# A change to a kernel

A Trainium2 kernel in raw Bass. Each change is traced through the code before it is run; then its result is given, and at the end why.

## The inputs

From the reference program:

~~~python
kernel_name = 'mk_gnn_preln_d2_gnn_r64_6a6c5a'
~~~

The reference program's inputs, by name, type and shape:

~~~text
x: float32 [100000, 48]
src: int32 [25000]
dst: int32 [25000]
edge_attr_40: float32 [25000, 40]
edge_type_8: int32 [25000]
edge_weight: float32 [25000]
edge_weight1: float32 [25000, 1]
node_type_119: int32 [100000]
node_vec: float32 [100000]
L0_gnn_W1: float32 [48, 40]
L0_gnn_b1: float32 [48]
L0_gnn_W2: float32 [48, 48]
L0_gnn_b2: float32 [48]
L0_gnn_emb: float32 [119, 32]
L0_gnn_adaptW: float32 [32, 32]
L0_gnn_gamma: float32 [48]
L0_gnn_beta: float32 [48]
L1_gnn_weight1: float32 [8, 48, 48]
L1_gnn_weight2: float32 [8, 48, 48]
L1_gnn_bias1: float32 [48]
L1_gnn_bias2: float32 [48]
~~~

## The kernel

This version passes the check below. Parts that the changes do not touch are left out, as marked.

~~~python
from contextlib import ExitStack
import concourse.bass as bass
from concourse import mybir
import numpy as np
F32 = mybir.dt.float32
I32 = mybir.dt.int32
ALU = mybir.AluOpType
ACT = mybir.ActivationFunctionType
CONSTS = 13 * 16
AX_X = mybir.AxisListType.X
P = 128
N = 100000
E = 25000
H = 48
RAD = 40
NREL = 8
NTYPE = 119
GEMB = 32
CUTOFF = 6.0
EPS = 1e-5
TILES = 4
BE = TILES * P
NBLOCK = -(-E // BE)
NR = 16
NP = NBLOCK * P * NR
NULL = N
DUMP = NP - 2 * P
assert NULL < DUMP and NP >= N
TW = H + 2
AW = H + 1
G1 = 2 * TILES + NR
G2 = TILES + NR
KW = (G2 + TILES) * H
CW1 = NREL * H
KC = CW1 // P
OFF = -1.0e30
ADDS = 16 * TILES
HALF = 64
SLOTS = 4
ROUNDS = NBLOCK // SLOTS
LOOPS = NBLOCK // 2
assert NBLOCK == 2 * LOOPS + 1 == SLOTS * ROUNDS + 1 and CW1 == KC * P
def build(nc, table, edge_idx, edge_rows, edge_feat, dist, norm, rel, w1t, b1, w2b, embt, adaptt,
          gamma, beta, rw1, rb1, rw2, rb2, out):
    agg0 = nc.dram_tensor("agg0", [NP, AW], F32).ap()
    agg1 = nc.dram_tensor("agg1", [NP, H], F32).ap()
    kept = nc.dram_tensor("kept", [NBLOCK, P, KW], F32).ap()
    x_mid = nc.dram_tensor("x_mid", [NBLOCK, P, NR * H], F32).ap()
    table_chunks = table.rearrange("(c p r) w -> c p (r w)", p=P, r=NR)
    agg0_chunks = agg0.rearrange("(c p r) w -> c p (r w)", p=P, r=NR)
    agg1_chunks = agg1.rearrange("(c p r) w -> c p (r w)", p=P, r=NR)
    out_chunks = out.rearrange("(c p r) w -> c p (r w)", p=P, r=NR)
    with ExitStack() as ctx:
        def sb(name, shape, dt=F32):
            return ctx.enter_context(nc.sbuf_tensor(name, shape, dt))
        def sem(name):
            return ctx.enter_context(nc.semaphore(name))
        def pair_of(make, name, *args):
            return [make(f"{name}_{s}", *args) for s in range(2)]
        def slots_of(make, name, *args):
            return [make(f"{name}_{s}", *args) for s in range(SLOTS)]
        ident = sb("ident", [P, P])
        iota_type = sb("iota_type", [P, NTYPE])
        iota_rel = sb("iota_rel", [P, NREL])
        earlier = sb("earlier", [P, 2 * P])
        dump_id = sb("dump_id", [P, TILES // 2, 2])
        zeros = sb("zeros", [P, NR * AW])
        bias_rows = sb("bias_rows", [P, NR, H])
        half_pi = sb("half_pi", [P, 1])
        eps = sb("eps", [P, 1])
        w1t_sb = sb("w1t_sb", [RAD, H])
        b1_sb = sb("b1_sb", [P, 1])
        w2b_sb = sb("w2b_sb", [P, H])
        embt_sb = sb("embt_sb", [GEMB, NTYPE])
        adaptt_sb = sb("adaptt_sb", [GEMB, GEMB])
        ada = sb("ada", [GEMB, NTYPE])
        q_sb = sb("q_sb", [NTYPE, NTYPE])
        gamma_b = sb("gamma_b", [P, H])
        beta_b = sb("beta_b", [P, H])
        rb2_b = sb("rb2_b", [P, H])
        rw1_sb = sb("rw1_sb", [H + NREL, CW1])
        rw2_sb = sb("rw2_sb", [P, KC, HALF])
        dist_sb = sb("dist_sb", [P, NBLOCK * TILES])
        cw_a = sb("cw_a", [P, NBLOCK * TILES])
        cw_b = sb("cw_b", [P, NBLOCK * TILES])
        cw_all = sb("cw_all", [P, NBLOCK * TILES])
        idx = pair_of(sb, "idx", [P, 2 * TILES], I32)
        rows = pair_of(sb, "rows", [P, BE], I32)
        feat = pair_of(sb, "feat", [RAD, BE])
        nodes = pair_of(sb, "nodes", [P, G1, TW])
        once = pair_of(sb, "once", [P, TILES], I32)
        kept_out = pair_of(sb, "kept_out", [P, G2 + TILES, H])
        sums = pair_of(sb, "sums", [P, TILES, AW])
        stats = sb("stats", [P, G1, 6])
        mean2 = sb("mean2", [P, G1])
# ... lines 96 to 125 left out
        chunk_x = pair_of(sb, "chunk_x", [P, NR, TW])
        norm_all = sb("norm_all", [P, NBLOCK * TILES])
        rel_all = sb("rel_all", [P, NBLOCK * TILES], I32)
        dkey = pair_of(sb, "dkey", [P, TILES], I32)
        once1 = pair_of(sb, "once1", [P, TILES], I32)
# ... lines 131 to 152 left out
        ygam = sb("ygam", [P, G2, H])
        h2 = sb("h2", [P, TILES, H + NREL])
        h2n = sb("h2n", [P, TILES, H])
        h2_t = sb("h2_t", [H + NREL, BE])
        hid1 = sb("hid1", [P, KC, BE])
        msg1_t = sb("msg1_t", [P, BE // 2])
# ... lines 159 to 163 left out
        def psum(name, shape):
            return ctx.enter_context(nc.psum_tensor(name, shape, F32))
# ... lines 166 to 171 left out
        consts_in = sem("consts_in")
        rw1_in = sem("rw1_in")
        rb1_in = sem("rb1_in")
        agg0_set = sem("agg0_set")
        agg1_set = sem("agg1_set")
        idx_in = pair_of(sem, "idx_in")
# ... lines 178 to 193 left out
        S = {n: sem(n) for n in names1 + names2}
# ... lines 195 to 199 left out
        adds0_done = sem("adds0_done")
        adds1_done = sem("adds1_done")
        added1 = pair_of(sem, "added1")
        x_stored = pair_of(sem, "x_stored")
        last_in = slots_of(sem, "last_in")
        out_done = sem("out_done")
        x_beta_done = sem("x_beta_done")
        out_stored = slots_of(sem, "out_stored")
        pool_set = sem("pool_set")
        vec_set = sem("vec_set")
        act_set = sem("act_set")
        pe_set = sem("pe_set")
        sp_steps = sem("sp_steps")
        pool_steps = sem("pool_steps")
        act_steps = sem("act_steps")
        pe_steps = sem("pe_steps")
        def hold(eng, steps, semaphore, value):
            eng.wait_ge(semaphore, value)
            eng.sem_inc(steps, 1)
        def ready(b):
            return b + 3
        def free1(b):
            return b + 2
        def free2(b):
            return b + 1
        def run(eng, block_body):
            with eng.Fori(0, ROUNDS) as i:
                for s in range(SLOTS):
                    block_body(i, s)
            block_body(ROUNDS, 0)
        def skewed(eng, turn):
            turn(0, 0, True, False, False, False)
            turn(0, 1, True, True, False, False)
            turn(1, 0, True, True, True, False)
            turn(1, 1, True, True, True, True)
            with eng.Fori(2, LOOPS) as i:
                turn(i, 0, True, True, True, True)
                turn(i, 1, True, True, True, True)
            turn(LOOPS, 0, True, True, True, True)
            turn(LOOPS, 1, False, True, True, True)
            turn(LOOPS + 1, 0, False, False, True, True)
            turn(LOOPS + 1, 1, False, False, False, True)
        def place(t):
            return (t % 2) * 2 + t // 2
        ps_hidden = [ps_h, ps_k[1]]
        def gate_rows(t):
            return (ps_m, ps_k[0])[t // 2][:, t % 2 * H:(t % 2 + 1) * H]
        blk = ctx.enter_context(nc.Block())
        @blk.sync
        def _(sp):
            def bc(a, n):
                return a.rearrange("(o n) -> o n", o=1).to_broadcast([P, n])
            def flat(a):
                return a.rearrange("o p w -> (o p) w")
            def stage1_early(i, s):
                b = i * 2 + s
                hold(sp, sp_steps, S["h1_done"], free2(b))
                sp.dma_start(feat[s][:, :], edge_feat[bass.ds(b, 1)].rearrange("o f e -> (o f) e")).then_inc(feat_in[s], 16)
                hold(sp, sp_steps, S["stats_done"], free2(b))
                hold(sp, sp_steps, S["same_done"], free2(b))
                hold(sp, sp_steps, S["once_done"], free2(b))
                sp.dma_start(idx[s][:, :], flat(edge_idx[bass.ds(b, 1)])).then_inc(idx_in[s], 16)
                sp.dma_start(rows[s][:, :], edge_rows[bass.ds(b, 1), BE:2 * BE].to_broadcast([P, BE])).then_inc(rows_in[s], 16)
            def stage1_late(i, s):
                b = i * 2 + s
                hold(sp, sp_steps, S["msg_done"], free2(b))
                hold(sp, sp_steps, S["hid_done"], free2(b))
                sp.dma_start(nodes[s][:, 2 * TILES:G1, :].rearrange("p r w -> p (r w)"),
                             flat(table_chunks[bass.ds(b, 1)])).then_inc(chunk_in[s], 16)
            def stage1_store(i, s):
                b = i * 2 + s
                sp.dma_start(flat(agg1_chunks[bass.ds(b, 1)]), bias_rows[:, :, :].rearrange("p r w -> p (r w)")).then_inc(agg1_set, 16)
                hold(sp, sp_steps, S["kept_done"], ready(b))
                sp.dma_start(flat(kept[bass.ds(b, 1)]), kept_out[s][:, :, :].rearrange("p r w -> p (r w)")).then_inc(kept_stored[s], 16)
            sp.dma_start(adaptt_sb[:, :], adaptt).then_inc(consts_in, 16)
            sp.dma_start(embt_sb[:, :], embt).then_inc(consts_in, 16)
            sp.dma_start(dist_sb[:, :], dist).then_inc(consts_in, 16)
            sp.dma_start(w1t_sb[:, :], w1t).then_inc(consts_in, 16)
            for h in (0, HALF):
                sp.dma_start(b1_sb[h:h + H, :], b1.rearrange("(n o) -> n o", o=1)).then_inc(consts_in, 16)
                sp.dma_start(w2b_sb[h:h + H + 1, :], w2b).then_inc(consts_in, 16)
            sp.dma_start(gamma_b[:, :], bc(gamma, H)).then_inc(consts_in, 16)
            sp.dma_start(beta_b[:, :], bc(beta, H)).then_inc(consts_in, 16)
            sp.dma_start(rb2_b[:, :], bc(rb2, H)).then_inc(consts_in, 16)
            sp.dma_start(norm_all[:, :], norm).then_inc(consts_in, 16)
            sp.dma_start(rel_all[:, :], rel).then_inc(consts_in, 16)
            sp.wait_ge(vec_set, 3)
            for s in range(2):
                stage1_early(0, s)
                stage1_late(0, s)
            stage1_early(1, 0)
            stage1_late(1, 0)
            stage1_early(1, 1)
            stage1_store(0, 0)
            stage1_late(1, 1)
            with sp.Fori(2, LOOPS) as i:
                stage1_early(i, 0)
                stage1_store(i - 2, 1)
                stage1_late(i, 0)
                stage1_early(i, 1)
                stage1_store(i - 1, 0)
                stage1_late(i, 1)
            stage1_early(LOOPS, 0)
            stage1_store(LOOPS - 2, 1)
            stage1_late(LOOPS, 0)
            stage1_store(LOOPS - 1, 0)
            stage1_store(LOOPS - 1, 1)
            stage1_store(LOOPS, 0)
            sp.wait_ge(kept_stored[0], 16 * (LOOPS + 1))
            sp.wait_ge(kept_stored[1], 16 * LOOPS)
            sp.wait_ge(added0[0], ADDS * (LOOPS + 1))
            sp.wait_ge(added0[1], ADDS * LOOPS)
            def stage2_idx(i, s):
                b = i * 2 + s
                hold(sp, sp_steps, S["tot_done"], free2(b))
                sp.dma_start(idx[s][:, :], flat(edge_idx[bass.ds(b, 1)])).then_inc(idx2_in[s], 16)
            def stage2_rows(i, s):
                b = i * 2 + s
                hold(sp, sp_steps, S["same1_done"], free2(b))
                hold(sp, sp_steps, S["once1_done"], free2(b))
                sp.dma_start(rows[s][:, :], edge_rows[bass.ds(b, 1), 0:BE].to_broadcast([P, BE])).then_inc(rows2_in[s], 16)
                sp.dma_start(dkey[s][:, :], flat(edge_idx[bass.ds(b, 1), :, 0:TILES])).then_inc(rows2_in[s], 16)
            def stage2_chunk(i, s, first):
                b = i * 2 + s
                hold(sp, sp_steps, S["x2_done"], free2(b))
                if not first:
                    hold(sp, sp_steps, x_stored[s], i * 16)
                sp.dma_start(agg_in[s][:, TILES:G2, :].rearrange("p r w -> p (r w)"),
                             flat(agg0_chunks[bass.ds(b, 1)])).then_inc(agg_chunk_in[s], 16)
                sp.dma_start(kept_in[s][:, :, :].rearrange("p r w -> p (r w)"), flat(kept[bass.ds(b, 1)])).then_inc(kept_got[s], 16)
                sp.dma_start(chunk_x[s][:, :, :].rearrange("p r w -> p (r w)"), flat(table_chunks[bass.ds(b, 1)])).then_inc(kept_got[s], 16)
            def stage2_store(i, s):
                b = i * 2 + s
                hold(sp, sp_steps, S["x2_done"], ready(b))
                sp.dma_start(flat(x_mid[bass.ds(b, 1)]), x2[s][:, TILES:G2, :].rearrange("p r w -> p (r w)")).then_inc(x_stored[s], 16)
            for s in range(2):
                stage2_idx(0, s)
                stage2_chunk(0, s, True)
            with sp.Fori(0, LOOPS - 1) as i:
                for s in range(2):
                    stage2_idx(i + 1, s)
                    stage2_rows(i, s)
                    stage2_store(i, s)
                    stage2_chunk(i + 1, s, False)
            stage2_idx(LOOPS, 0)
            stage2_rows(LOOPS - 1, 0)
            stage2_store(LOOPS - 1, 0)
# ... lines 347 to 354 left out
            sp.wait_ge(added1[1], ADDS * LOOPS)
            def stage3_loads(i, s, first):
                b = i * SLOTS + s
                if not first:
                    hold(sp, sp_steps, out_done, b - SLOTS + 3)
                    hold(sp, sp_steps, out_stored[s], i * 16)
                sp.dma_start(agg_last[s][:, :], flat(agg1_chunks[bass.ds(b, 1)])).then_inc(last_in[s], 16)
                sp.dma_start(x_last[s][:, :], flat(x_mid[bass.ds(b, 1)])).then_inc(last_in[s], 16)
            for s in range(SLOTS):
                stage3_loads(0, s, True)
            with sp.Fori(1, ROUNDS) as i:
                for s in range(SLOTS):
                    stage3_loads(i, s, False)
            stage3_loads(ROUNDS, 0, False)
            for s in range(SLOTS):
                sp.wait_ge(out_stored[s], 16 * (ROUNDS + (s == 0)))
        @blk.gpsimd
        def _(pool):
            nc.gpsimd.memset(zeros[:, :], 0.0).then_inc(pool_set, 1)
            nc.gpsimd.memset(ident[:, :], 0.0).then_inc(pool_set, 1)
            nc.gpsimd.memset(earlier[:, :], 1.0).then_inc(pool_set, 1)
            nc.gpsimd.memset(rw1_sb[:, :], OFF).then_inc(pool_set, 1)
            nc.gpsimd.memset(gate_in[0][:, :], 1.0).then_inc(pool_set, 1)
            nc.gpsimd.memset(gate_in[1][:, :], 1.0).then_inc(pool_set, 1)
            nc.gpsimd.memset(rw2_sb[:, :, :], 0.0).then_inc(pool_set, 1)
            nc.gpsimd.memset(half_pi[:, :], float(np.pi / 2)).then_inc(pool_set, 1)
            nc.gpsimd.memset(eps[:, :], EPS).then_inc(pool_set, 1)
            nc.gpsimd.iota(iota_type[:, :], pattern=[[1, NTYPE]], base=0, channel_multiplier=0,
                           allow_small_or_imprecise_dtypes=True).then_inc(pool_set, 1)
            nc.gpsimd.iota(iota_rel[:, :], pattern=[[1, NREL]], base=0, channel_multiplier=0,
                           allow_small_or_imprecise_dtypes=True).then_inc(pool_set, 1)
            nc.gpsimd.iota(dump_id[:, :, :], pattern=[[0, TILES // 2], [P, 2]], base=DUMP, channel_multiplier=1,
                           allow_small_or_imprecise_dtypes=True).then_inc(pool_set, 1)
            pool.wait_ge(pool_set, 12)
            nc.gpsimd.affine_select(out=ident[:, :], in_=ident[:, :], compare_op=ALU.not_equal, fill=1.0, base=0,
                                    pattern=[[-1, P]], channel_multiplier=1).then_inc(pool_set, 1)
            nc.gpsimd.affine_select(out=earlier[:, P:2 * P], in_=earlier[:, P:2 * P], compare_op=ALU.is_gt, fill=0.0,
                                    base=0, pattern=[[-1, P]], channel_multiplier=1).then_inc(pool_set, 1)
            pool.sem_inc(adds0_done, 2)
            pool.sem_inc(adds1_done, 2)
            def was_added0(i, s):
                hold(pool, adds0_done, added0[s], (i + 1) * ADDS)
            def was_added1(i, s):
                hold(pool, adds1_done, added1[s], (i + 1) * ADDS)
            def gather_ends(i, s, half):
                b = i * 2 + s
                if half == 0:
                    hold(pool, pool_steps, idx_in[s], (i + 1) * 16)
                    hold(pool, pool_steps, S["hid_ends_done"], free2(b))
                    hold(pool, pool_steps, S["zdst_done"], free2(b))
                else:
                    hold(pool, pool_steps, S["msg_done"], free2(b))
                for t in range((1 - half) * TILES, (2 - half) * TILES):
                    pool.indirect_dma_start(nodes[s][:, t, :], None, table,
                                            bass.IndirectOffsetOnAxis(ap=idx[s][:, t:t + 1], axis=0)).then_inc(ends_in[s], 16)
            def add0(i, s, q):
                b = i * 2 + s
                if q == 0:
                    hold(pool, pool_steps, S["once_done"], ready(b))
                    hold(pool, pool_steps, S["sums_copied"], ready(b))
                else:
                    hold(pool, pool_steps, added0[s], i * ADDS + 32 * q)
                for t in (2 * q, 2 * q + 1):
                    pool.indirect_dma_start(agg0, bass.IndirectOffsetOnAxis(ap=once[s][:, t:t + 1], axis=0),
                                            sums[s][:, t, :], None, compute_op=ALU.add).then_inc(added0[s], 16)
            for s in range(2):
                gather_ends(0, s, 0)
                gather_ends(0, s, 1)
            gather_ends(1, 0, 0)
            pool.wait_ge(agg0_set, 16 * NBLOCK)
            add0(0, 0, 0)
            gather_ends(1, 0, 1)
            add0(0, 0, 1)
            with pool.Fori(1, LOOPS) as i:
                gather_ends(i, 1, 0)
                was_added0(i - 1, 0)
                add0(i - 1, 1, 0)
                gather_ends(i, 1, 1)
                add0(i - 1, 1, 1)
                gather_ends(i + 1, 0, 0)
                was_added0(i - 1, 1)
                add0(i, 0, 0)
                gather_ends(i + 1, 0, 1)
                add0(i, 0, 1)
            was_added0(LOOPS - 1, 0)
            add0(LOOPS - 1, 1, 0)
            add0(LOOPS - 1, 1, 1)
            was_added0(LOOPS - 1, 1)
            add0(LOOPS, 0, 0)
            add0(LOOPS, 0, 1)
            pool.wait_ge(added0[0], ADDS * (LOOPS + 1))
            def gather_agg0(i, s):
                b = i * 2 + s
                hold(pool, pool_steps, idx2_in[s], (i + 1) * 16)
                hold(pool, pool_steps, S["ydiv_done"], free2(b))
                for t in range(TILES):
                    pool.indirect_dma_start(agg_in[s][:, t, :], None, agg0,
                                            bass.IndirectOffsetOnAxis(ap=idx[s][:, TILES + t:TILES + t + 1], axis=0)).then_inc(agg_ends_in[s], 16)
            def add1(i, s):
                b = i * 2 + s
                hold(pool, pool_steps, S["once1_done"], ready(b))
                hold(pool, pool_steps, S["sums1_copied"], ready(b))
                for q in range(TILES // 2):
                    if q:
                        hold(pool, pool_steps, added1[s], i * ADDS + 32 * q)
                    for t in (2 * q, 2 * q + 1):
                        pool.indirect_dma_start(agg1, bass.IndirectOffsetOnAxis(ap=once1[s][:, t:t + 1], axis=0),
                                                sums1[s][:, t, :], None, compute_op=ALU.add).then_inc(added1[s], 16)
            for i, s in ((0, 0), (0, 1), (1, 0), (1, 1), (2, 0)):
                gather_agg0(i, s)
            pool.wait_ge(agg1_set, 16 * NBLOCK)
            gather_agg0(2, 1)
            add1(0, 0)
            gather_agg0(3, 0)
            was_added1(0, 0)
            add1(0, 1)
            with pool.Fori(2, LOOPS - 1) as i:
                gather_agg0(i + 1, 1)
                was_added1(i - 2, 1)
                add1(i - 1, 0)
                gather_agg0(i + 2, 0)
                was_added1(i - 1, 0)
                add1(i - 1, 1)
            was_added1(LOOPS - 3, 1)
            add1(LOOPS - 2, 0)
            for i, s in ((LOOPS - 2, 1), (LOOPS - 1, 0), (LOOPS - 1, 1), (LOOPS, 0)):
# ... lines 481 to 484 left out
        def _(pe):
# ... lines 486 to 491 left out
            nc.tensor.matmul(ps_q[0:NTYPE, 0:NTYPE], embt_sb[:, :], ada[:, :], start=True, stop=True).then_inc(pe_set, 1)
            pe.wait_ge(pool_set, 14)
            pe.wait_ge(vec_set, 2)
            def h1(i, s):
                b = i * 2 + s
                hold(pe, pe_steps, feat_in[s], (i + 1) * 16)
                hold(pe, pe_steps, S["gate_in_done"], free2(b))
                for h in range(2):
                    last = nc.tensor.matmul(ps_hidden[s][HALF * h:HALF * h + H, 0:BE // 2], w1t_sb[:, :],
                                            feat[s][:, h * (BE // 2):(h + 1) * (BE // 2)], start=True, stop=True)
                last.then_inc(S["h1_done"], 1)
            def sums_of_pairs(s, width, m, at):
                for q in range(TILES // 2):
                    a = 2 * q
                    nc.tensor.matmul(ps_s[:, a * width:(a + 1) * width], same_a[s][:, q, :], m[:, at(a), :], start=True, stop=False)
                    nc.tensor.matmul(ps_s[:, a * width:(a + 1) * width], same_b[s][:, q, 0:P], m[:, at(a + 1), :], start=False, stop=True)
                    last = nc.tensor.matmul(ps_s[:, (a + 1) * width:(a + 2) * width], same_b[s][:, q, P:2 * P], m[:, at(a + 1), :],
                                            start=True, stop=True)
                return last
            def stage1(i, s):
                b = i * 2 + s
                hold(pe, pe_steps, S["onehot_done"], ready(b))
                hold(pe, pe_steps, S["onehot_copied"], free1(b))
                for t in range(TILES):
                    last = nc.tensor.transpose(ps_t[0:NTYPE, t * P:(t + 1) * P], onehot[:, t, :], ident[:, :])
                last.then_inc(S["onehot_t_done"], 1)
                hold(pe, pe_steps, S["onehot_copied"], ready(b))
                hold(pe, pe_steps, S["logit_done"], free1(b))
                for t in range(TILES):
                    last = nc.tensor.matmul(ps_q[:, t * NTYPE:(t + 1) * NTYPE], onehot_t[:, t, :], q_sb[:, :], start=True, stop=True)
                last.then_inc(S["q_done"], 1)
                hold(pe, pe_steps, S["gate_in_done"], ready(b))
                hold(pe, pe_steps, S["msg_done"], free1(b))
                for t in range(TILES):
                    h = HALF * (t // 2)
                    last = nc.tensor.matmul(gate_rows(t), gate_in[s][h:h + H + 1, t % 2 * P:(t % 2 + 1) * P],
                                            w2b_sb[h:h + H + 1, :], start=True, stop=True)
                last.then_inc(S["gate_done"], 1)
                hold(pe, pe_steps, S["same_done"], ready(b))
                hold(pe, pe_steps, S["msg_done"], ready(b))
                hold(pe, pe_steps, S["sums_copied"], free1(b))
                sums_of_pairs(s, AW, msg, lambda t: t).then_inc(S["sums_done"], 1)
            h1(0, 0)
            h1(0, 1)
            with pe.Fori(0, LOOPS - 1) as i:
                stage1(i, 0)
                stage1(i, 1)
                h1(i + 1, 0)
                h1(i + 1, 1)
            stage1(LOOPS - 1, 0)
            stage1(LOOPS - 1, 1)
            h1(LOOPS, 0)
            stage1(LOOPS, 0)
            pe.wait_ge(rw1_in, 32)
            pe.wait_ge(rb1_in, 16 * NREL)
            def stage2(i, s, y, e, d, f):
                b = i * 2 + s
                if e:
                    hold(pe, pe_steps, S["rel_done"], ready(b - 1))
                    hold(pe, pe_steps, S["h2_done"], ready(b - 1))
                    hold(pe, pe_steps, S["h2t_copied"], free1(b - 1))
                    for t in range(TILES):
                        last = nc.tensor.transpose(ps_t[0:H + NREL, t * P:(t + 1) * P], h2[:, t, :], ident[:, :])
                    last.then_inc(S["h2t_done"], 1)
                if d:
                    hold(pe, pe_steps, S["m1_copied"], ready(b - 2))
                    hold(pe, pe_steps, S["msg1_done"], free1(b - 2))
                    for t in range(TILES // 2):
                        last = nc.tensor.transpose(ps_q[:, t * P:(t + 1) * P], msg1_t[:, t * P:(t + 1) * P], ident[:, :])
                    last.then_inc(S["m1t_done"], 1)
                if f:
                    hold(pe, pe_steps, S["same1_done"], ready(b - 3))
                    hold(pe, pe_steps, S["msg1_done"], ready(b - 3))
                    hold(pe, pe_steps, S["sums1_copied"], free1(b - 3))
                    sums_of_pairs(1 - s, H, msg1[1 - s], place).then_inc(S["sums1_done"], 1)
                if e:
                    hold(pe, pe_steps, S["h2t_copied"], ready(b - 1))
                    for k in range(KC):
                        hold(pe, pe_steps, S[f"relu{k}_done"], free1(b - 1))
                        nc.tensor.matmul(ps_k[k][:, :], rw1_sb[:, k * P:(k + 1) * P], h2_t[:, :],
                                         start=True, stop=True).then_inc(S[f"k{k}_done"], 1)
                if e:
                    hold(pe, pe_steps, S["m1_copied"], free1(b - 1))
                    for k in range(KC):
                        hold(pe, pe_steps, S[f"relu{k}_done"], ready(b - 1))
                        for h in range(2):
                            last = nc.tensor.matmul(ps_m[HALF * h:HALF * (h + 1), 0:BE // 2], rw2_sb[:, k, :],
                                                    hid1[:, k, h * (BE // 2):(h + 1) * (BE // 2)], start=(k == 0), stop=(k == KC - 1))
                    last.then_inc(S["m1_done"], 1)
            skewed(pe, stage2)
        @blk.scalar
        def _(act):
            for n in ("onehot_copied", "gate_in_done", "std_done", "hid_ends_done", "hid_done", "sums_copied", "ysq_done",
                      "ystd_done", "esq_done", "estd_done", "h2_done", "h2t_copied", "relu0_done", "relu1_done",
                      "relu2_done", "m1_copied", "sums1_copied"):
                act.sem_inc(S[n], 2)
            act.wait_ge(pool_set, 12)
            with act.Fori(0, NBLOCK) as c:
                act.dma_start(agg0_chunks[bass.ds(c, 1)].rearrange("o p w -> (o p) w"), zeros[:, :]).then_inc(agg0_set, 16)
            act.dma_start(rw1_sb[0:H, :], rw1).then_inc(rw1_in, 16)
            act.dma_start(rw2_sb[:, :, 0:H], rw2.rearrange("(k p) h -> p k h", p=P)).then_inc(rw1_in, 16)
            for r in range(NREL):
                act.dma_start(rw1_sb[H + r:H + r + 1, r * H:(r + 1) * H], rb1.rearrange("(o n) -> o n", o=1)).then_inc(rb1_in, 16)
            act.wait_ge(vec_set, 4)
            nc.scalar.activation(cw_b[:, :], cw_a[:, :], ACT.Sin, bias=half_pi[:, :], scale=-float(np.pi) / CUTOFF).then_inc(act_set, 1)
            def gate_hidden(i, s):
                b = i * 2 + s
                hold(act, act_steps, S["h1_done"], ready(b))
                hold(act, act_steps, S["gate_done"], free2(b))
                for h in (0, HALF):
                    last = nc.scalar.activation(gate_in[s][h:h + H, :], ps_hidden[s][h:h + H, 0:BE // 2], ACT.Silu,
                                                bias=b1_sb[h:h + H, :], scale=1.0)
                last.then_inc(S["gate_in_done"], 1)
            def turned_and_std(i, s):
                b = i * 2 + s
                hold(act, act_steps, S["onehot_t_done"], ready(b))
                hold(act, act_steps, S["q_done"], free1(b))
                nc.scalar.copy(onehot_t[:, :, :].rearrange("p t e -> p (t e)"), ps_t[0:NTYPE, :]).then_inc(S["onehot_copied"], 1)
                hold(act, act_steps, S["var_done"], ready(b))
                hold(act, act_steps, S["rstd_done"], free1(b))
                nc.scalar.activation(std[:, :], var[:, :], ACT.Sqrt, bias=eps[:, :], scale=1.0 / H).then_inc(S["std_done"], 1)
            def hidden_and_sums(i, s):
                b = i * 2 + s
                hold(act, act_steps, S["kept_done"], free2(b))
                hold(act, act_steps, S["shift_done"], ready(b))
                for r in range(G2):
                    at = r + TILES
                    row = nc.scalar.activation(hid[s][:, r, :], nodes[s][:, at, 0:H], ACT.Relu, bias=shift[s][:, at:at + 1],
                                               scale=rstd[s][:, at:at + 1], accum_out=hsum[s][:, r:r + 1])
                    if r == TILES - 1:
                        row.then_inc(S["hid_ends_done"], 1)
                row.then_inc(S["hid_done"], 1)
                hold(act, act_steps, adds0_done, free2(b))
                hold(act, act_steps, S["sums_done"], ready(b))
                nc.scalar.copy(sums[s][:, :, :].rearrange("p t w -> p (t w)"), ps_s[:, 0:TILES * AW]).then_inc(S["sums_copied"], 1)
            act.wait_ge(consts_in, CONSTS)
            turned_and_std(0, 0)
            with act.Fori(0, LOOPS) as i:
                gate_hidden(i, 0)
                gate_hidden(i, 1)
                hidden_and_sums(i, 0)
                turned_and_std(i, 1)
                hidden_and_sums(i, 1)
                turned_and_std(i + 1, 0)
            gate_hidden(LOOPS, 0)
            hidden_and_sums(LOOPS, 0)
            def stage2(i, s, y, e, d, f):
                b = i * 2 + s
                if e:
                    hold(act, act_steps, S["ecen_done"], ready(b - 1))
                    hold(act, act_steps, S["evar_done"], free1(b - 1))
                    nc.scalar.activation(sq[:, :, :], cen[:, :, :], ACT.Square).then_inc(S["esq_done"], 1)
                if y:
                    hold(act, act_steps, S["ycen_done"], ready(b))
                    hold(act, act_steps, S["yvar_done"], free1(b))
                    nc.scalar.activation(ysq[:, :, :], ycen2[:, :, :], ACT.Square).then_inc(S["ysq_done"], 1)
                if d:
# ... lines 649 to 662 left out
                if e:
# ... lines 664 to 667 left out
                    hold(act, act_steps, S["k2_done"], free1(b - 1))
                    nc.scalar.copy(h2_t[:, :], ps_t[0:H + NREL, :]).then_inc(S["h2t_copied"], 1)
                if f:
                    hold(act, act_steps, adds1_done, free2(b - 3))
# ... lines 672 to 679 left out
            def stage3(i, s):
                b = i * SLOTS + s
                hold(act, act_steps, out_done, ready(b))
                act.dma_start(out_chunks[bass.ds(b, 1)].rearrange("o p w -> (o p) w"), out_sb[s][:, :]).then_inc(out_stored[s], 16)
            run(act, stage3)
        @blk.vector
        def _(dve):
# ... lines 687 to 694 left out
            V = nc.vector
            def cols(a, n):
                return a.unsqueeze(2).to_broadcast([P, a.shape[1], n])
            def each(a, n):
                return a.unsqueeze(1).to_broadcast([P, n, a.shape[1]])
# ... lines 700 to 714 left out
            dve.wait_ge(act_set, 5)
            dve.wait_ge(pool_set, 14)
            def same_node(s, keys):
                for q in range(TILES // 2):
                    a = 2 * q
                    V.tensor_scalar(same_a[s][:, q, :], rows[s][:, a * P:(a + 1) * P], keys[:, a:a + 1], None, ALU.is_equal)
                    last = V.tensor_scalar(same_b[s][:, q, :], rows[s][:, a * P:(a + 2) * P],
                                           keys[:, a + 1:a + 2], None, ALU.is_equal)
                return last
            def count_ahead(s, keys, work, counts):
                for t in range(TILES):
                    a = t - t % 2
                    n = P * (1 + t % 2)
                    last = V.scalar_tensor_tensor(out=work[:, t, 0:n], in0=rows[s][:, a * P:a * P + n], scalar=keys[:, t:t + 1],
                                                  in1=earlier[:, 2 * P - n:2 * P], op0=ALU.is_equal, op1=ALU.mult,
                                                  accum_out=counts[:, t:t + 1])
                return last
            dump = dump_id[:, :, :].rearrange("p q a -> p (q a)")
            def keep_hidden(i, s):
                b = i * 2 + s
                dve.wait_ge(S["hid_done"], ready(b))
                V.tensor_scalar(hmean[:, :], hsum[s][:, :], -1.0 / H, None, ALU.mult).then_inc(S["hmean_done"], 1)
                dve.wait_ge(S["hmean_done"], ready(b))
                V.tensor_tensor(kept_out[s][:, 0:G2, :], hid[s][:, :, :], cols(hmean[:, :], H), ALU.add).then_inc(S["kept_done"], 1)
            def stage1(i, s, behind, first):
                b = i * 2 + s
                keys = idx[s][:, TILES:2 * TILES]
# ... lines 742 to 747 left out
                for r in range(G1):
                    last = V.bn_stats(stats[:, r, :], nodes[s][:, r, 0:H])
                last.then_inc(S["stats_done"], 1)
                dve.wait_ge(S["stats_done"], ready(b))
                def of(n):
                    return stats[:, :, n:n + 1].rearrange("p r o -> p (r o)")
# ... lines 754 to 769 left out
                node_w = nodes[s][:, 0:TILES, H:H + 1].rearrange("p t o -> p (t o)")
                V.tensor_tensor(coef[:, :], node_w, cw_all[:, bass.ds(b * TILES, TILES)], ALU.mult).then_inc(S["coef_done"], 1)
                dve.wait_ge(S["turned_done"], ready(b))
                dve.wait_ge(adds0_done, free2(b))
# ... lines 774 to 777 left out
                V.scalar_tensor_tensor(out=shift[s][:, :], in0=mean2[:, :], scalar=-0.5, in1=rstd[s][:, :], op0=ALU.mult,
                                       op1=ALU.mult).then_inc(S["shift_done"], 1)
                if not first:
                    dve.wait_ge(kept_stored[s], i * 16)
                V.tensor_tensor(kept_out[s][:, G2:G2 + TILES, :], nodes[s][:, TILES:2 * TILES, 0:H], each(beta_b[:, :], TILES), ALU.add)
                dve.wait_ge(S["shift_done"], ready(b))
                for t in range(TILES):
                    last = V.tensor_scalar(zdst[:, t, :], nodes[s][:, t, 0:H], rstd[s][:, t:t + 1], shift[s][:, t:t + 1],
                                           ALU.mult, ALU.add)
                last.then_inc(S["zdst_done"], 1)
                if behind:
                    keep_hidden(i + s - 1, 1 - s)
# ... lines 790 to 794 left out
                for t in range(TILES):
                    last = V.scalar_tensor_tensor(out=junk_q[:, t, :], in0=iota_type[:, :],
                                                  scalar=nodes[s][:, t, H + 1:H + 2].bitcast(I32),
                                                  in1=ps_q[:, t * NTYPE:(t + 1) * NTYPE], op0=ALU.is_equal, op1=ALU.mult,
                                                  accum_out=logit[:, t:t + 1])
                last.then_inc(S["logit_done"], 1)
                dve.wait_ge(S["logit_done"], ready(b))
                dve.wait_ge(S["hdst_done"], ready(b))
                dve.wait_ge(S["gate_done"], ready(b))
                for t in range(TILES):
                    last = V.scalar_tensor_tensor(out=msg_raw[:, t, :], in0=gate_rows(t), scalar=logit[:, t:t + 1],
                                                  in1=hdst[:, t, :], op0=ALU.add, op1=ALU.mult, accum_out=msum[:, t:t + 1])
                last.then_inc(S["raw_done"], 1)
                dve.wait_ge(S["raw_done"], ready(b))
                V.tensor_scalar(mmean[:, :], msum[:, :], -1.0 / H, None, ALU.mult).then_inc(S["mmean_done"], 1)
# ... lines 810 to 814 left out
            stage1(0, 1, True, True)
            with dve.Fori(1, LOOPS) as i:
                stage1(i, 0, True, False)
                stage1(i, 1, True, False)
            stage1(LOOPS, 0, True, False)
            keep_hidden(LOOPS, 0)
            def stage2(i, s, y, e, d, f):
# ... lines 822 to 838 left out
                if e:
                    dve.wait_ge(S["emean_done"], ready(b - 1))
                    V.tensor_tensor(cen[:, :, :], x2[1 - s][:, 0:TILES, :], cols(nmean[:, :], H), ALU.add).then_inc(S["ecen_done"], 1)
                    dve.wait_ge(S["h2t_done"], free1(b - 1))
                    V.tensor_tensor(h2[:, :, H:H + NREL], each(iota_rel[:, :], TILES),
                                    rel_all[:, bass.ds((b - 1) * TILES, TILES)].unsqueeze(2).to_broadcast([P, TILES, NREL]),
                                    ALU.is_equal).then_inc(S["rel_done"], 1)
                if y:
# ... lines 847 to 878 left out
                if d:
# ... lines 880 to 884 left out
                    V.tensor_tensor(msg1[s][:, :, :], ps_q[:, 0:2 * P].rearrange("p (t h) -> p t h", t=TILES)[:, :, 0:H],
                                    cols(norm_all[:, bass.ds((b - 2) * TILES, TILES)], H), ALU.mult).then_inc(S["msg1_done"], 1)
                if y:
                    dve.wait_ge(S["ynrm_done"], ready(b))
# ... lines 889 to 893 left out
            def stage3(i, s):
                b = i * SLOTS + s
                dve.wait_ge(last_in[s], (i + 1) * 32)
                V.tensor_tensor(x_beta[s % 2][:, :, :], x_last[s][:, :].rearrange("p (r h) -> p r h", r=NR), each(beta_b[:, :], NR),
                                ALU.add).then_inc(x_beta_done, 1)
                dve.wait_ge(x_beta_done, ready(b))
                V.scalar_tensor_tensor(out=out_sb[s][:, :], in0=agg_last[s][:, :], scalar=0.0,
                                       in1=x_beta[s % 2][:, :, :].rearrange("p r h -> p (r h)"),
                                       op0=ALU.max, op1=ALU.add).then_inc(out_done, 1)
            run(dve, stage3)
def kernel(**inputs):
    import concourse.bacc as bacc
    from concourse.bass_utils import run_bass_kernel_spmd
    a = {k: np.asarray(v) for k, v in inputs.items()}
    ep = NBLOCK * BE
    def edges(v, fill=0):
        full = np.full((ep,), fill, v.dtype)
        full[:E] = v.reshape(-1)
        return full.reshape(NBLOCK, TILES, P)
    def columns(v):
        return v.transpose(0, 2, 1)
    src, dst = edges(a["src"], NULL), edges(a["dst"], NULL)
    table = np.zeros((NP, TW), np.float32)
    table[:N, :H] = a["x"]
    table[:N, H] = a["node_vec"]
    table[:N, H + 1] = a["node_type_119"].astype(np.int32).view(np.float32)
    feat = np.zeros((ep, RAD), np.float32)
    feat[:E] = a["edge_attr_40"]
    arrays = {
        "table": table,
        "edge_idx": np.concatenate([columns(dst), columns(src)], 2),
        "edge_rows": np.concatenate([dst.reshape(NBLOCK, BE), src.reshape(NBLOCK, BE)], 1),
        "edge_feat": feat.reshape(NBLOCK, BE, RAD).transpose(0, 2, 1),
        "dist": columns(edges(a["edge_weight"])).transpose(1, 0, 2).reshape(P, NBLOCK * TILES),
        "norm": columns(edges(a["edge_weight1"]))[:, :, [0, 2, 1, 3]].transpose(1, 0, 2).reshape(P, NBLOCK * TILES),
        "rel": columns(edges(a["edge_type_8"])).transpose(1, 0, 2).reshape(P, NBLOCK * TILES),
        "w1t": a["L0_gnn_W1"].T,
        "b1": a["L0_gnn_b1"],
# ... lines 932 to 935 left out
        "beta": a["L0_gnn_beta"],
        "rw1": a["L1_gnn_weight1"].transpose(1, 0, 2).reshape(H, CW1),
        "rb1": a["L1_gnn_bias1"],
        "rw2": a["L1_gnn_weight2"].reshape(CW1, H),
        "rb2": a["L1_gnn_bias2"],
    }
    nc = bacc.Bacc("TRN2", target_bir_lowering=False, num_devices=1)
    given, aps = {}, []
    for name, v in arrays.items():
        v = np.ascontiguousarray(v)
        given[f"in_{name}"] = v
        aps.append(nc.dram_tensor(f"in_{name}", v.shape, mybir.dt.from_np(v.dtype), kind="ExternalInput").ap())
    out = nc.dram_tensor("out_0", (NP, H), F32, kind="ExternalOutput").ap()
# ... lines 949 to 952 left out
~~~

## The check

Each version is built for the chip and then run in the instruction-level simulator with its race detector on. The run must end, and the outputs must be finite and agree with the reference within bounds. A version can fail by a data race, a semaphore race, a deadlock, NaN or inf, wrong values, a read of memory that it has not written, or a refusal by the build. The simulator fills memory that was never written with NaN and refuses most reads of bytes that still belong to an earlier tile.

## Change 1, to the kernel above

~~~diff
--- before.py
+++ after.py
@@ -38,6 +38,8 @@
 HALF = 64
 SLOTS = 4
 ROUNDS = NBLOCK // SLOTS
+ZEROS_ACT = NBLOCK // 3
+ZEROS_MID = NBLOCK * 3 // 4
 LOOPS = NBLOCK // 2
 assert NBLOCK == 2 * LOOPS + 1 == SLOTS * ROUNDS + 1 and CW1 == KC * P
 def build(nc, table, edge_idx, edge_rows, edge_feat, dist, norm, rel, w1t, b1, w2b, embt, adaptt,
@@ -251,6 +253,10 @@
                 return a.rearrange("(o n) -> o n", o=1).to_broadcast([P, n])
             def flat(a):
                 return a.rearrange("o p w -> (o p) w")
+            def zero_chunks(first, last):
+                sp.wait_ge(pool_set, 1)
+                with sp.Fori(first, last) as c:
+                    sp.dma_start(flat(agg0_chunks[bass.ds(c, 1)]), zeros[:, :]).then_inc(agg0_set, 16)
             def stage1_early(i, s):
                 b = i * 2 + s
                 hold(sp, sp_steps, S["h1_done"], free2(b))
@@ -271,6 +277,7 @@
                 sp.dma_start(flat(agg1_chunks[bass.ds(b, 1)]), bias_rows[:, :, :].rearrange("p r w -> p (r w)")).then_inc(agg1_set, 16)
                 hold(sp, sp_steps, S["kept_done"], ready(b))
                 sp.dma_start(flat(kept[bass.ds(b, 1)]), kept_out[s][:, :, :].rearrange("p r w -> p (r w)")).then_inc(kept_stored[s], 16)
+            stage1_early(0, 0)
             sp.dma_start(adaptt_sb[:, :], adaptt).then_inc(consts_in, 16)
             sp.dma_start(embt_sb[:, :], embt).then_inc(consts_in, 16)
             sp.dma_start(dist_sb[:, :], dist).then_inc(consts_in, 16)
@@ -283,13 +290,20 @@
             sp.dma_start(rb2_b[:, :], bc(rb2, H)).then_inc(consts_in, 16)
             sp.dma_start(norm_all[:, :], norm).then_inc(consts_in, 16)
             sp.dma_start(rel_all[:, :], rel).then_inc(consts_in, 16)
+            stage1_late(0, 0)
+            stage1_early(0, 1)
+            stage1_late(0, 1)
+            zero_chunks(ZEROS_ACT, ZEROS_MID)
+            stage1_early(1, 0)
+            zero_chunks(ZEROS_MID, NBLOCK)
+            stage1_late(1, 0)
+            sp.wait_ge(pool_set, 12)
+            sp.dma_start(rw1_sb[0:H, :], rw1).then_inc(rw1_in, 16)
+            sp.dma_start(rw2_sb[:, :, 0:H], rw2.rearrange("(k p) h -> p k h", p=P)).then_inc(rw1_in, 16)
+            for r in range(NREL):
+                sp.dma_start(rw1_sb[H + r:H + r + 1, r * H:(r + 1) * H], rb1.rearrange("(o n) -> o n", o=1)).then_inc(rb1_in, 16)
+            stage1_early(1, 1)
             sp.wait_ge(vec_set, 3)
-            for s in range(2):
-                stage1_early(0, s)
-                stage1_late(0, s)
-            stage1_early(1, 0)
-            stage1_late(1, 0)
-            stage1_early(1, 1)
             stage1_store(0, 0)
             stage1_late(1, 1)
             with sp.Fori(2, LOOPS) as i:
@@ -421,9 +435,9 @@
                 gather_ends(0, s, 0)
                 gather_ends(0, s, 1)
             gather_ends(1, 0, 0)
+            gather_ends(1, 0, 1)
             pool.wait_ge(agg0_set, 16 * NBLOCK)
             add0(0, 0, 0)
-            gather_ends(1, 0, 1)
             add0(0, 0, 1)
             with pool.Fori(1, LOOPS) as i:
                 gather_ends(i, 1, 0)
@@ -585,13 +599,9 @@
                       "ystd_done", "esq_done", "estd_done", "h2_done", "h2t_copied", "relu0_done", "relu1_done",
                       "relu2_done", "m1_copied", "sums1_copied"):
                 act.sem_inc(S[n], 2)
-            act.wait_ge(pool_set, 12)
-            with act.Fori(0, NBLOCK) as c:
+            act.wait_ge(pool_set, 1)
+            with act.Fori(0, ZEROS_ACT) as c:
                 act.dma_start(agg0_chunks[bass.ds(c, 1)].rearrange("o p w -> (o p) w"), zeros[:, :]).then_inc(agg0_set, 16)
-            act.dma_start(rw1_sb[0:H, :], rw1).then_inc(rw1_in, 16)
-            act.dma_start(rw2_sb[:, :, 0:H], rw2.rearrange("(k p) h -> p k h", p=P)).then_inc(rw1_in, 16)
-            for r in range(NREL):
-                act.dma_start(rw1_sb[H + r:H + r + 1, r * H:(r + 1) * H], rb1.rearrange("(o n) -> o n", o=1)).then_inc(rb1_in, 16)
             act.wait_ge(vec_set, 4)
             nc.scalar.activation(cw_b[:, :], cw_a[:, :], ACT.Sin, bias=half_pi[:, :], scale=-float(np.pi) / CUTOFF).then_inc(act_set, 1)
             def gate_hidden(i, s):
~~~

### Trace

1. The diff, in order.
 - Constants: `ZEROS_ACT = NBLOCK // 3`, `ZEROS_MID = NBLOCK * 3 // 4`.
 - SP helper `zero_chunks`: waits `pool_set` 1, copies `zeros` to `agg0`, increments `agg0_set`.
 - SP prologue: `stage1_early(0, 0)` goes before the constant loads (`feat`, `idx`, `rows`).
 - SP: the other first loads, two zeroing ranges and the `rw1_sb`/`rw2_sb` loads (`rw1_in`, `rb1_in`) follow the constants; `wait_ge(vec_set, 3)` goes down to just before `stage1_store(0, 0)`.
 - Pool: `gather_ends(1, 0, 1)` goes before the `agg0_set` wait and `add0(0, 0, 0)`.
 - ACT: `wait_ge(pool_set, 12)` becomes 1, the zeroing loop shrinks to `ZEROS_ACT`, the weight loads leave.

2. Coverage of the zeroing. BE = 512, so NBLOCK = ceil(25000/512) = 49, LOOPS = 24. `ZEROS_ACT` = 16 and `ZEROS_MID` = 147 // 4 = 36. ACT writes chunks 0..15, SP writes 16..35 and 36..48: 16 + 20 + 13 = 49, disjoint. `agg0_set` reaches 784, exactly `pool.wait_ge(agg0_set, 16 * NBLOCK)`. Only the full total is awaited, so two issuing queues do no harm; the Trainium skill's DMA page says that a full count means all data landed.

3. Can `pool_set >= 1` be met by another increment than that of `zeros`? All increments come from Pool instructions, and `memset(zeros)` is issued first. The Trainium skill gives GpSimd as per-Q7 strict FIFO, and an instruction completes when all eight cores have finished. No core finishes a later memset before its share of `zeros`, so the first increment is that of `zeros`.

4. Weight loads on SP. `rw1_sb` gets `OFF` from the fourth memset, `rw2_sb` zeros from the seventh. SP executes `sp.wait_ge(pool_set, 12)` before both, and the thirteenth increment follows Pool's own wait for 12, so 12 means all twelve fills are done. Totals are 2 × 16 = 32 and 8 × 16 = 128, as in `pe.wait_ge(rw1_in, 32)` and `pe.wait_ge(rb1_in, 16 * NREL)`. The rb1 rows 48..55 and the rw1 rows 0..47 are disjoint.

5. Early loads before `vec_set` 3. Does that wait guard a buffer they fill? `stage1_store` reads `bias_rows`, and the wait remains before its first call. `feat`, `idx`, `rows` and `nodes` are filled by SP or Pool with holds of their own. `stage1_early(0, 0)` needs `h1_done >= 1`, and `stats_done`, `same_done`, `once_done >= 1`. Those first counts come from PE and DVE setup lines that are left out. If they stood after a `consts_in` wait, SP would be stuck, since the constants are now issued later. ACT's printed block opens with its own `sem_inc(S[n], 2)`, but the PE and DVE lines cannot be read, so nothing is rested on this.

6. SP progress. `stage1_early(1, 0)` has b = 2: `free2(2)` = 3 needs block 0 through `h1`, `stats`, `same` and `once`. `stage1_late(1, 0)` needs `msg_done` and `hid_done` at 3, again block 0. `stage1_early(1, 1)` needs 4, blocks 0 and 1. Do those need an add into `agg0`, and so the zero chunks still behind SP? The printed waits are `adds0_done >= free2(b)`, 1 and 2 for blocks 0 and 1, met by `pool.sem_inc(adds0_done, 2)`. No printed line closes a cycle.

7. Pool move. `gather_ends(1, 0, 1)` has b = 2 and half 1, so it waits `msg_done >= 3`, message 0 done, and writes `nodes[0]` at t = 0..3. Message 0 needs block 0's gathers, issued before, and no adds. It then waits for 784 on `agg0_set`; SP reaches its last zeroing after block 0's early steps, independent of Pool's adds. In the middle trips of the `Fori` the order is unchanged, and so is the tail. No cycle appears here either.

8. ACT's weaker wait. What did the value 12 cover? ACT later touches `zeros` (memset 1), `gate_in` (5, 6), `half_pi` (8) and `eps` (9).
 - `gate_in` is written in `gate_hidden` after `hold(act, act_steps, S["h1_done"], ready(b))`. Value 3 comes from PE's `h1(0, 0)`, which follows `pe.wait_ge(pool_set, 14)`. Ordered.
 - `eps` is read in `turned_and_std` after `onehot_t_done` at 3, from PE `stage1`, also behind that wait. Ordered.
 - `half_pi` is read by `nc.scalar.activation(cw_b[:, :], cw_a[:, :], ACT.Sin, bias=half_pi[:, :], ...)`. Its predecessors on ACT are now `act.wait_ge(pool_set, 1)`, sixteen DMA issues and `act.wait_ge(vec_set, 4)`.

9. Does `vec_set` 4 carry the memset of `half_pi`? The increment comes from the DVE setup, partly left out. The printed DVE lines show `dve.wait_ge(act_set, 5)` and only then `dve.wait_ge(pool_set, 14)`. The Sin itself increments `act_set`, so that Pool wait stands after the Sin in the visible order. The input `cw_a` is a matter of `dist_sb`, which arrives by an SP DMA. SP issues it before its first Pool wait, and `stage1_early(0, 0)` waits for no Pool semaphore. PE's `ps_q` product of `embt_sb` and `ada` stands before `pe.wait_ge(pool_set, 14)`, so a chain through PE's setup shows no Pool wait before it either. With `pool_set` at 1 only `zeros` is known filled, while `memset(half_pi[:, :], ...)` is seven instructions later on another engine.

10. Effect. Pool writes `half_pi` and ACT reads it as a pointer bias with no printed ordering edge. Engines run independently, and the Trainium skill's architecture overview calls unsynchronised access to one memory a real hazard. In time, Pool may well finish first, since ACT awaits constants from HBM, so the values could be right; a race detector judges by the missing edge. Only an unseen Pool wait in the DVE or PE setup could supply it, and the printed wait for 14 after each makes a second one improbable.

11. Weighing. Zero ranges, semaphore totals, the Pool move and the weight loads hold on the printed lines. The left-out setup increments leave a small chance of a hang that would be met earlier. The strongest finding is the read of `half_pi` after the wait fell from 12 to 1: its write is the eighth Pool memset and nothing shown orders it with the Sin. The forecast is a data race on `half_pi` between the Pool memset and the ACT activation.

Verdict before the run: it fails with a data race (chance of passing: 14 in 100).

### Result

The version failed with a data race.

~~~text
RaceCondition: Single-core race (core 0)
READ(half_pi) without proper synchronization with prior op WRITE(half_pi) which is Pool instruction #12, but this READ is only synchronized with Pool instructions through #5.
Prior Instruction I-578 :  PL Memset out=[dt.float32@half_pi_set:[[1, 128], [1, 1]]] mode=Const constant=1070141403  update:S[pool_set]++1
Current Instruction I-1932 : ACT Activation wait:S[vec_set]>=4 out=[dt.float32@cw_b_set:[[196, 128], [1, 196]]] in=[dt.float32@cw_a_set:[[196, 128], [1, 196]], dt.float32@half_pi_set:[[1, 128], [1, 1]], -0.5235987755982988, 0] func=ActivationFunctionType.Sin  update:S[act_set]++1
~~~

## Trying a fix

Steps 8 to 10 found this fault: Pool instruction #12 is `memset(half_pi)`, and the ACT Sin is synchronized only through #5, the `zeros` fill. The weakened wait caused it. Waiting for 12 after the zeroing loop restores the edge, keeps zeroing early and also covers `eps` and `gate_in`.

~~~diff
--- before.py
+++ after.py
@@ -603,4 +603,5 @@
             with act.Fori(0, ZEROS_ACT) as c:
                 act.dma_start(agg0_chunks[bass.ds(c, 1)].rearrange("o p w -> (o p) w"), zeros[:, :]).then_inc(agg0_set, 16)
+            act.wait_ge(pool_set, 12)
             act.wait_ge(vec_set, 4)
             nc.scalar.activation(cw_b[:, :], cw_a[:, :], ACT.Sin, bias=half_pi[:, :], scale=-float(np.pi) / CUTOFF).then_inc(act_set, 1)
~~~

The count 12 includes the eighth memset, so the bias read is ordered after its write. Pool's twelve fills wait for nothing, so the new wait cannot close a cycle, and increments 13 and 14 follow Pool's own wait for 12. What remains is a second fault that the first one hid, in the moved loads or the left-out setup lines; the printed totals and holds make that unlikely. Chance of passing: 87 in 100.

The patched version passed the check.

The run confirms that the wait for 12 closes the reported race, that no further fault stops the check, and that the moved loads and gathers pass together with it; the patched version was not run on a chip. The patch cures the fault and orders slightly more than the bias needs, since fills nine to twelve are awaited too. The overlap given up is the Sin with those fills. ACT's share of the early zeroing is kept.

## Why change 1 failed

A read on one engine of what another engine wrote needs an ordering edge from that write; the race detector asks for it whatever the timing. Before the change, ACT's wait for 12 at the head of its block supplied it.

On a chip the hazard is real, since engines synchronise only through semaphores. A stale bias would corrupt `cw_b`. Whether it would strike is open: sixteen DMA issues and a wait on DVE stand before the read, so the memset likely lands first (not run).

The trace in hindsight. The forecast was right, with the true cause. Steps 8 and 9 decided it by asking what the value 12 had covered. Step 9's account of `vec_set` 4 leaned on left-out DVE setup, and its placing of the Pool wait "after the Sin" took `act_set` 5 to include the Sin's increment while the other increments are unseen; the message settles that no edge existed. The hang doubt of step 5, repeated in step 11, is settled by the patched version, which keeps the same SP order, adds only one ACT wait and ran to its end. The 49 zeroed chunks, the total of 784, the moved gathers and the weight loads also stand unchanged in it.

To carry over. When a wait is lowered, list every buffer the old count covered and find, for each later read or write of it on that engine, the wait that still covers it, directly or through another engine, pointer biases included.
